# A change to a kernel

A Trainium2 kernel in raw Bass. Each change is traced through the code before it is run; then its result is given, and at the end why.

## The inputs

From the reference program:

~~~python
kernel_name = 'mk_seq_preln_d1_jaxref_r8_eccf03'
_drawn_inputs = setup_inputs
def setup_inputs(seed: int=0):
    np.random.seed(seed)
    _w = jnp.asarray
    def _L0_attn_setup():
        import jax, jax.numpy as jnp
        import numpy as np
        BATCH, SEQ, HIDDEN = (2, 512, 512)
        HEADS, HEAD_DIM, BLOCK = (32, 128, 32)
        LAYER_IDX, N_LAYERS = (1, 32)
        EPS = 1e-05
        def _decays():
            base = 1.0 / 2.0 ** (8.0 / HEADS)
            exponent = jnp.arange(HEADS, dtype=jnp.float32) + 1.0
            factor = 1.0 - LAYER_IDX / (N_LAYERS - 1 + 1e-05) + 1e-05
            slope = (base ** exponent * factor)[:, None, None]
            r = jnp.arange(BLOCK, dtype=jnp.float32) + 1.0
            q_decay = jnp.exp(-slope * r[:, None])
            k_decay = jnp.exp(-slope * (BLOCK - r)[:, None])
            diff = r[:, None] - r[None, :]
            diag = slope[None] * diff[None, None]
            diag = jnp.where(diag >= 0, -diag, -jnp.inf)
            diag_decay = jnp.exp(diag)
            block_decay = jnp.exp(-slope * BLOCK)
            return (q_decay, k_decay, diag_decay, block_decay)
        key = jax.random.key(seed)
        ks = jax.random.split(key, 5)
        s = 0.02
        return {'hidden_states': jax.random.normal(ks[0], (BATCH, SEQ, HIDDEN), jnp.float32), 'qkv_w': jax.random.normal(ks[1], (3 * HEADS * HEAD_DIM, HIDDEN), jnp.float32) * s, 'out_w': jax.random.normal(ks[2], (HIDDEN, HEADS * HEAD_DIM), jnp.float32) * s, 'gate_w': jax.random.normal(ks[3], (HEADS * HEAD_DIM, HIDDEN), jnp.float32) * s, 'norm_w': jnp.ones((HEADS * HEAD_DIM,), jnp.float32)}
    _L0_attn_in = _L0_attn_setup()
    def _L0_ffn_setup():
        import jax, jax.numpy as jnp
        import numpy as np
        TOP_K = 2
        key = jax.random.key(seed)
        k0, k1, k2 = jax.random.split(key, 3)
        B, S, D, H, E = (4, 256, 512, 512, 8)
        sc = 1.0 / np.sqrt(D).astype(np.float32)
        x = jax.random.normal(k0, (B, S, D), dtype=jnp.float32)
        W_gate = jax.random.normal(k1, (D, E), dtype=jnp.float32) * sc
        b_gate = jnp.zeros((E,), dtype=jnp.float32)
        W_e = jax.random.normal(k2, (E, D, H), dtype=jnp.float32) * sc
        b_e = jnp.zeros((E, H), dtype=jnp.float32)
        return {'x': x, 'W_gate': W_gate, 'b_gate': b_gate, 'W_e': W_e, 'b_e': b_e}
    _L0_ffn_in = _L0_ffn_setup()
    _d = {'L0_attn_hidden_states': _L0_attn_in['hidden_states'], 'L0_attn_qkv_w': _L0_attn_in['qkv_w'], 'L0_attn_out_w': _L0_attn_in['out_w'], 'L0_attn_gate_w': _L0_attn_in['gate_w'], 'L0_attn_norm_w': _L0_attn_in['norm_w'], 'L0_ffn_W_gate': _L0_ffn_in['W_gate'], 'L0_ffn_b_gate': _L0_ffn_in['b_gate'], 'L0_ffn_W_e': _L0_ffn_in['W_e'], 'L0_ffn_b_e': _L0_ffn_in['b_e']}
    _x0 = _d['L0_attn_hidden_states']
    _d['L0_attn_hidden_states'] = jax.random.normal(jax.random.fold_in(jax.random.key(seed), 1), (1, 1024, 512), dtype=_x0.dtype)
    del _x0
    return _d
def setup_inputs(seed=0):
    import zlib
    import numpy as np
    out = dict(_drawn_inputs(seed))
    spreads = {'L0_attn_norm_w': (1.0, 0.2), 'L0_ffn_b_gate': (0.0, 0.1), 'L0_ffn_b_e': (0.0, 0.1)}
    factors = {}
    for name, (base, spread) in spreads.items():
        noise = np.random.default_rng([zlib.crc32(name.encode()), seed]).standard_normal(out[name].shape)
        drawn = base * np.exp(spread * noise) if base else spread * noise
        out[name] = jnp.asarray(drawn.astype(out[name].dtype))
    for name, factor in factors.items():
        out[name] = (out[name] * factor).astype(out[name].dtype)
    return out
~~~

## The kernel

This version passes the check below. Parts that the changes do not touch are left out, as marked.

~~~python
from contextlib import ExitStack
import numpy as np
import concourse.bass as bass
from concourse import mybir
from concourse.alu_op_type import AluOpType as ALU
F32 = mybir.dt.float32
F32R = mybir.dt.float32r
ACT = mybir.ActivationFunctionType
AX_X = mybir.AxisListType.X
P = 128
TOKENS, HID = 1024, 512
HEADS, HD = 32, 128
EXPERTS, TOP_K = 8, 2
EPS = 1e-5
TILES = TOKENS // P
HC = HID // P
HALF = TOKENS // 2
WCOLS = 3 * HD + 2 * HD
V0 = 3 * HD
BANKS = 6
ORDER = [("q", 0), ("k", 0), ("q", 1), ("k", 1), ("g", 0), ("g", 1)]
COL = {"q": 0, "k": HD, "g": 2 * HD}
PIECES = BANKS * HC // TILES
MASK, QD, KD, BD, NW = 0, HD, 2 * HD, 2 * HD + 1, 2 * HD + 2
CCOLS = 2 * HD + 3
KVN = TILES - 1
LAST = HEADS + 2
FIRST = 4
class Phase:
    def __init__(self, base, reg=None):
        self.base, self.reg, self.half = base, reg, base % 2
    def times(self, n, plus=0):
        c = n * self.base + plus
        return c if self.reg is None else self.reg * (2 * n) + c
    def pair(self, n, plus=0):
        c = n * (self.base // 2) + plus
        return c if self.reg is None else self.reg * n + c
    def flags(self):
        if self.reg is not None:
            return True, True, self.half == 1, True
        g = self.base
        return 1 <= g <= HEADS, g < HEADS, self.half == 1 and 3 <= g < HEADS, g >= 2
def need(eng, semaphore, value):
    if not isinstance(value, int) or value > 0:
        eng.wait_ge(semaphore, value)
def layer(nc, x, weights, experts, head_consts, w_gate, b_gate, b_exp, tri, out):
    with ExitStack() as ctx:
        def sb(name, shape, dt=F32):
            return ctx.enter_context(nc.sbuf_tensor(name, shape, dt))
        def psum(name):
            return ctx.enter_context(nc.psum_tensor(name, [P, 512], F32))
        def sem(name):
            return ctx.enter_context(nc.semaphore(name))
        xs = sb("xs", [P, TILES, HID])
        yacc = sb("yacc", [P, TILES, HID])
        xh = sb("xh", [P, HC, TOKENS], F32R)
        xl = sb("xl", [P, HC, TOKENS], F32R)
        raw = [sb(f"raw{j}", [P, HC, WCOLS]) for j in range(2)]
        wh = [sb(f"wh{j}", [P, HC, WCOLS], F32R) for j in range(2)]
        wl = [sb(f"wl{j}", [P, HC, WCOLS], F32R) for j in range(2)]
        qT = [sb(f"qT{j}", [P, TOKENS]) for j in range(2)]
        kT = [sb(f"kT{j}", [P, TOKENS]) for j in range(2)]
        gT = [sb(f"gT{j}", [P, TOKENS]) for j in range(2)]
        qdT = [sb(f"qdT{j}", [P, TOKENS]) for j in range(2)]
        v = sb("v", [P, TILES, 2 * HD])
        cst = [sb(f"cst{j}", [P, CCOLS]) for j in range(2)]
        kn = sb("kn", [P, HD])
        pm = sb("pm", [P, P])
        kv = [sb(f"kv{j}", [P, HD]) for j in range(2)]
        sq = [sb(f"sq{j}", [P, HALF]) for j in range(2)]
        gt = [sb(f"gt{j}", [P, HALF]) for j in range(2)]
        gh = [sb(f"gh{j}", [P, TOKENS], F32R) for j in range(2)]
        gl = [sb(f"gl{j}", [P, TOKENS], F32R) for j in range(2)]
        sqacc = sb("sqacc", [P, TOKENS])
        ident = sb("ident", [P, P])
        ones = sb("ones", [P, 2])
        stats = sb("stats", [P, TILES, 6])
        mv = sb("mv", [P, TILES, 2])
        var = sb("var", [P, TILES])
        root = sb("root", [P, TILES])
        inv = sb("inv", [P, TILES])
        tmp = sb("tmp", [P, TILES])
        rstd = sb("rstd", [P, TILES])
        rs = sb("rs", [P, TILES])
        negm = sb("negm", [P, TILES])
        wgh = sb("wgh", [P, HC, P], F32R)
# ... lines 87 to 95 left out
        z, relu = gt, sq
        wg = qT[0][:, 0:HC * P].rearrange("p (c n) -> p c n", c=HC)
        lgT = qT[1][0:EXPERTS, :]
        ps_proj = [psum(f"ps_proj{j}") for j in range(2)]
        ps_vo = psum("ps_vo")
        ps_t = psum("ps_t")
        ps_s = psum("ps_s")
        ps_kv = psum("ps_kv")
        ps_o = [psum(f"ps_o{j}") for j in range(2)]
        ps_out = [ps_vo, ps_proj[0], ps_proj[1], ps_kv]
        x_in = [sem(f"x_in{t}") for t in range(TILES)]
        raw_in = [sem(f"raw_in{j}") for j in range(2)]
# ... lines 108 to 124 left out
        proj_done = sem("proj_done")
        proj_ready = sem("proj_ready")
        qd_ready = sem("qd_ready")
        v_done = sem("v_done")
        v_ready = sem("v_ready")
        t_done = sem("t_done")
        kn_ready = sem("kn_ready")
        s_done = sem("s_done")
        pm_ready = sem("pm_ready")
        kv_done = sem("kv_done")
        kv_ready = sem("kv_ready")
        o_done = sem("o_done")
# ... lines 137 to 148 left out
        logit_ready = sem("logit_ready")
        logit_turned = sem("logit_turned")
        rms_done = sem("rms_done")
        logit_done = sem("logit_done")
        routed = sem("routed")
        f_done = sem("f_done")
        z_ready = sem("z_ready")
        relu_ready = sem("relu_ready")
        f_added = sem("f_added")
        step = sem("step")
        block = ctx.enter_context(nc.Block())
        G1 = TILES // 2
        G2 = 2
        GROUPS = TILES // G2
        SCALED = 3
        SPLITS = HC * (LAST // 2)
        def expert_splits(e):
            return SPLITS + HC * (e // 2 + e % 2)
        def loop(engine):
            return nc.Fori(0, (HEADS - FIRST) // 2, engines=[engine], hint_back_edge=True)
        @block.sync
        def _(sp):
            for t in range(G1):
                sp.dma_start(xs[:, t, :], x[t * P:(t + 1) * P, :]).then_inc(x_in[t], 16)
            sp.dma_start(raw[0][:, :, :], weights[0]).then_inc(raw_in[0], 16)
            for t in range(G1, TILES):
                sp.dma_start(xs[:, t, :], x[t * P:(t + 1) * P, :]).then_inc(x_in[t], 16)
            sp.dma_start(raw[1][:, :, :], weights[1]).then_inc(raw_in[1], 16)
            sp.dma_start(bg[:, :], b_gate).then_inc(small_in, 16)
            sp.dma_start(tri_sb[:, :, :], tri).then_inc(small_in, 16)
            def phase(g):
                attend, project, goes_out, before = g.flags()
                j = g.half
                if project:
                    if before:
                        need(sp, gl_ready, g.times(2, -2))
                    sp.dma_start(cst[j][:, :], head_consts[g.times(1)]).then_inc(cst_in[j], 16)
                    need(sp, w_lo[j], g.pair(HC, HC))
                    sp.dma_start(raw[j][:, :, :], weights[g.times(1, 2)]).then_inc(raw_in[j], 16)
            for g in range(FIRST):
                phase(Phase(g))
            with loop(mybir.EngineType.SP) as r:
                phase(Phase(FIRST, r))
                phase(Phase(FIRST + 1, r))
            sp.wait_ge(o_done, 2 * (HEADS - 1))
            sp.dma_start(wg, w_gate).then_inc(small_in, 16)
            sp.wait_ge(o_done, 2 * HEADS)
            sp.dma_start(bias[0], b_exp[0].broadcast_to([P, HID])).then_inc(bias_in[0], 16)
            sp.wait_ge(w_lo[1], SPLITS)
            sp.dma_start(raw[1][:, :, 0:HID], experts[1]).then_inc(raw_in[1], 16)
            for e in range(EXPERTS):
                if e + 1 < EXPERTS:
                    need(sp, z_ready, TILES * e)
                    sp.dma_start(bias[(e + 1) % 2], b_exp[e + 1].broadcast_to([P, HID])).then_inc(bias_in[(e + 1) % 2], 16)
                if e + 2 < EXPERTS:
# ... lines 204 to 210 left out
        def _(pool):
            nc.gpsimd.memset(ident[:, :], 0.0).then_inc(ident_made, 1)
            pool.wait_ge(ident_made, 1)
            nc.gpsimd.affine_select(out=ident[:, :], in_=ident[:, :], compare_op=ALU.not_equal, fill=1.0,
                                    base=0, pattern=[[-1, P]], channel_multiplier=1).then_inc(ident_made, 1)
            nc.gpsimd.memset(ones[:, :], 1.0).then_inc(zeroed, 1)
# ... lines 217 to 224 left out
            def add_squares(g, head, k):
                pool.wait_ge(sq_ready, g.times(2, 2 * head + k + 1))
                need(pool, sq_added, g.times(2, 2 * head + k))
                cols = slice(k * HALF, (k + 1) * HALF)
                nc.gpsimd.tensor_tensor(sqacc[:, cols], sqacc[:, cols], sq[k][:, :], ALU.add).then_inc(sq_added, 1)
            def phase(g):
                attend, project, goes_out, before = g.flags()
                j = g.half
                if before:
                    add_squares(g, -2, 1)
                if project:
                    pool.wait_ge(cst_in[j], g.pair(16, 16))
                    for k in range(2):
                        pool.wait_ge(proj_ready, g.times(BANKS, 2 * k + 1))
                        cols = slice(k * HALF, (k + 1) * HALF)
                        nc.gpsimd.tensor_tensor(
                            qdT[j][:, cols].rearrange("p (c i) -> p c i", i=P),
                            qT[j][:, cols].rearrange("p (c i) -> p c i", i=P),
                            cst[j][:, QD:QD + P].unsqueeze(1).broadcast_to([P, HALF // P, P]),
                            ALU.mult).then_inc(qd_ready, 1)
                if attend:
                    add_squares(g, -1, 0)
# ... lines 247 to 253 left out
            for t in range(TILES):
                if t < SCALED:
                    pool.wait_ge(y_scaled, t + 1)
                else:
                    pool.wait_ge(rs_ready, 1)
                    nc.gpsimd.tensor_scalar(yacc[:, t, :], yacc[:, t, :], rs[:, t:t + 1], None,
# ... lines 260 to 262 left out
            for n in range(EXPERTS * TILES):
                t = n % TILES
                pool.wait_ge(relu_ready, n + 1)
                if n >= TILES:
                    pool.wait_ge(f_added, n - TILES + 1)
                else:
                    pool.wait_ge(xn_ready, TILES + t + 1)
                nc.gpsimd.tensor_tensor(xs[:, t, :], xs[:, t, :], relu[n % 2][:, :], ALU.add).then_inc(f_added, 1)
        @block.scalar
        def _(act):
            def roots(cols, count):
                act.wait_ge(var_ready, count)
                nc.scalar.activation(root[:, cols], var[:, cols], ACT.Sqrt).then_inc(root_ready, 1)
            def x_hi(n):
                t = n % TILES
                act.wait_ge(xt_done, n + 1)
                nc.scalar.activation(xh[:, :, t * P:(t + 1) * P],
                                     ps_o[n % 2][:, :].rearrange("p (c i) -> p c i", i=P),
                                     ACT.Copy).then_inc(xh_ready, 1)
            def w_hi_chunk(j, c, cols=WCOLS):
                nc.scalar.activation(wh[j][:, c, 0:cols], raw[j][:, c, 0:cols], ACT.Copy).then_inc(w_hi[j], 1)
            def phase(g):
                attend, project, goes_out, before = g.flags()
                j = g.half
                prev = 1 - j
                def squares(head, k):
                    act.wait_ge(o_done, g.times(2, 2 * head + k + 1))
                    need(act, sq_added, g.times(2, 2 * head + k - 1))
                    nc.scalar.activation(sq[k][:, :], ps_o[k][:, :], ACT.Square).then_inc(sq_ready, 1)
                def gated_hi(head, k):
                    m = (j + head) % 2
                    act.wait_ge(gt_ready, g.times(2, 2 * head + k + 1))
                    nc.scalar.activation(gh[m][:, k * HALF:(k + 1) * HALF], gt[k][:, :], ACT.Copy,
                                         scale=cst[m][:, NW:NW + 1]).then_inc(gh_ready, 1)
                for s in range(TILES):
                    if attend:
                        if s == 0:
                            act.wait_ge(cst_in[prev], g.pair(16, 16 * j))
                        act.wait_ge(t_done, g.times(TILES, s + 1 - TILES))
                        nc.scalar.activation(kn[:, :], ps_t[:, 0:HD], ACT.Copy,
                                             scale=cst[prev][:, KD:KD + 1]).then_inc(kn_ready, 1)
                    if project and j == 0 and s >= 1:
                        act.wait_ge(v_done, g.pair(TILES, s))
                        nc.scalar.activation(v[:, s - 1, :], ps_vo[:, 0:2 * HD], ACT.Silu).then_inc(v_ready, 1)
                    if g.reg is None and g.base == 0 and s == 2:
                        for t in range(G1, TILES):
                            x_hi(t)
                    if before and s == 0:
                        squares(-2, 1)
                    if before and s == 1:
                        if j == 0:
                            need(act, y_done, g.pair(TILES, -TILES))
                        gated_hi(-2, 1)
                    if attend and s == 4:
                        squares(-1, 0)
                    if attend and s == 5:
                        if goes_out:
                            act.wait_ge(y_done, g.pair(TILES, 4 - TILES))
                        gated_hi(-1, 0)
                    if project:
                        for b, (what, th) in enumerate(ORDER):
                            if (HC * b + HC - 1) // PIECES != s:
                                continue
                            act.wait_ge(proj_done, g.times(BANKS, b + 1))
                            if what == "g" and before:
                                act.wait_ge(gt_ready, g.times(2, -2))
                            dst = {"q": qT, "k": kT, "g": gT}[what][j][:, th * HALF:(th + 1) * HALF]
                            src = ps_proj[b % 2][:, :]
                            if what == "g":
                                nc.scalar.activation(dst, src, ACT.Tanh, scale=0.5).then_inc(proj_ready, 1)
                            else:
                                nc.scalar.activation(dst, src, ACT.Silu).then_inc(proj_ready, 1)
                    if s % 2 == 0 and g.times(1) is not None and (g.reg is not None or g.base + 1 < LAST):
                        if s == 0:
                            act.wait_ge(raw_in[prev], g.pair(16, 16 + 16 * j))
                            if j == 1:
                                act.wait_ge(v_done, g.pair(TILES, TILES))
                            elif before:
                                act.wait_ge(proj_done, g.times(BANKS))
                                need(act, y_done, g.pair(TILES, -TILES))
                        w_hi_chunk(prev, s // 2)
                if project and j == 0:
                    act.wait_ge(v_done, g.pair(TILES, TILES))
                    nc.scalar.activation(v[:, TILES - 1, :], ps_vo[:, 0:2 * HD], ACT.Silu).then_inc(v_ready, 1)
            roots(slice(0, G1), 1)
            act.wait_ge(raw_in[0], 16)
            for c in range(HC):
                w_hi_chunk(0, c)
                x_hi(c)
            roots(slice(G1, TILES), 2)
            for g in range(FIRST):
                phase(Phase(g))
            with loop(mybir.EngineType.Activation) as r:
                phase(Phase(FIRST, r))
                phase(Phase(FIRST + 1, r))
            for g in (HEADS, HEADS + 1):
                phase(Phase(g))
            roots(slice(0, TILES), 3)
            act.wait_ge(small_in, 3 * 16)
            nc.scalar.activation(wgh[:, :, :], wg, ACT.Copy).then_inc(wg_hi, 1)
            act.wait_ge(rs_ready, 1)
            def scale_y(t):
                nc.scalar.activation(yacc[:, t, :], yacc[:, t, :], ACT.Copy,
                                     scale=rs[:, t:t + 1]).then_inc(y_scaled, 1)
            def x2_norm(m):
                roots(slice(m * G2, (m + 1) * G2), 4 + m)
                act.wait_ge(norm_ready, m + 1)
                for t in range(m * G2, (m + 1) * G2):
                    nc.scalar.activation(yacc[:, t, :], xs[:, t, :], ACT.Identity, bias=negm[:, t:t + 1],
                                         scale=rstd[:, t:t + 1]).then_inc(xn_ready, 1)
            def logits(k):
                act.wait_ge(logit_done, k + 1)
                nc.scalar.activation(lgT[:, k * HALF:(k + 1) * HALF], ps_s[0:EXPERTS, :], ACT.Identity,
                                     bias=bg[:, :]).then_inc(logit_ready, 1)
            def weigh(e, t):
                n = TILES * e + t
                if e == 0 and t % (TILES // 2) == 0:
                    act.wait_ge(routed, 2 * t // TILES + 1)
                act.wait_ge(z_ready, n + 1)
                if n >= 2:
                    act.wait_ge(f_added, n - 1)
                nc.scalar.activation(relu[n % 2][:, :], z[n % 2][:, :], ACT.Relu,
                                     scale=route[:, e, t:t + 1]).then_inc(relu_ready, 1)
            def w_hi_expert(e, c):
                j = e % 2
                if c == 0:
                    act.wait_ge(raw_in[j], 16 * (LAST // 2 + e // 2 + e % 2))
                    if e >= 2:
                        act.wait_ge(f_done, TILES * (e - 1))
                    else:
                        act.wait_ge(y_done, TILES * HEADS // 2)
                w_hi_chunk(j, c, HID)
            for t in range(SCALED):
                scale_y(t)
# ... lines 397 to 413 left out
        def _(dve):
            links = [0]
            def link(ins):
                links[0] += 1
                ins.then_inc(step, 1)
                dve.wait_ge(step, links[0])
            def inverse_root(cols, count, dst):
                dve.wait_ge(root_ready, count)
                link(nc.vector.reciprocal(inv[:, cols], root[:, cols]))
                link(nc.vector.tensor_tensor(tmp[:, cols], inv[:, cols], inv[:, cols], ALU.mult))
                link(nc.vector.tensor_tensor(tmp[:, cols], tmp[:, cols], var[:, cols], ALU.mult))
                link(nc.vector.tensor_scalar(tmp[:, cols], tmp[:, cols], -0.5, 1.5, ALU.mult, ALU.add))
                link(nc.vector.tensor_tensor(dst[:, cols], inv[:, cols], tmp[:, cols], ALU.mult))
            def norm_stats(t):
                link(nc.vector.bn_stats(stats[:, t, :], xs[:, t, :]))
                link(nc.vector.bn_aggr(mv[:, t, :], stats[:, t, :]))
            def variances(cols):
                nc.vector.tensor_scalar(var[:, cols], mv[:, cols, 1], EPS, None, ALU.add).then_inc(var_ready, 1)
            def normalise(cols, count):
                inverse_root(cols, count, rstd)
                for t in range(cols.start, cols.stop):
                    nc.vector.tensor_scalar(yacc[:, t, :], xs[:, t, :], mv[:, t, 0:1], rstd[:, t:t + 1],
                                            ALU.subtract, ALU.mult).then_inc(xn_ready, 1)
            def x_lo(n):
                t = n % TILES
                dve.wait_ge(xh_ready, n + 1)
                cols = slice(t * P, (t + 1) * P)
                nc.vector.tensor_tensor(xl[:, :, cols], ps_o[n % 2][:, :].rearrange("p (c i) -> p c i", i=P),
                                        xh[:, :, cols].bitcast(F32), ALU.subtract).then_inc(xl_ready, 1)
            def w_lo_chunk(j, c, count, cols=WCOLS):
                dve.wait_ge(w_hi[j], count)
                nc.vector.tensor_tensor(wl[j][:, c, 0:cols], raw[j][:, c, 0:cols],
                                        wh[j][:, c, 0:cols].bitcast(F32), ALU.subtract).then_inc(w_lo[j], 1)
            def phase(g):
                attend, project, goes_out, before = g.flags()
                j = g.half
                prev = 1 - j
                def gated(head, k):
                    m = (j + head) % 2
                    dve.wait_ge(sq_ready, g.times(2, 2 * head + k + 1))
                    dve.wait_ge(proj_ready, g.times(BANKS, BANKS * head + 5 + k))
                    nc.vector.scalar_tensor_tensor(gt[k][:, :], gT[m][:, k * HALF:(k + 1) * HALF], 1.0,
                                                   ps_o[k][:, :], ALU.add, ALU.mult).then_inc(gt_ready, 1)
                def gated_lo(head, k):
                    m = (j + head) % 2
                    cols = slice(k * HALF, (k + 1) * HALF)
                    dve.wait_ge(gh_ready, g.times(2, 2 * head + k + 1))
                    nc.vector.scalar_tensor_tensor(gl[m][:, cols], gt[k][:, :], cst[m][:, NW:NW + 1],
                                                   gh[m][:, cols].bitcast(F32),
                                                   ALU.mult, ALU.subtract).then_inc(gl_ready, 1)
                def add_y(t):
                    if g.reg is None and g.base == 3 and t == 0:
                        dve.wait_ge(yacc_zeroed, 1)
                    dve.wait_ge(y_done, g.pair(TILES, t + 1 - TILES))
                    nc.vector.tensor_tensor(yacc[:, t, :], yacc[:, t, :], ps_vo[:, :], ALU.add).then_inc(y_added, 1)
                for s in range(TILES):
                    if attend:
                        if s == 0:
                            dve.wait_ge(cst_in[prev], g.pair(16, 16 * j))
                        dve.wait_ge(s_done, g.times(TILES, s + 1 - TILES))
                        nc.vector.tensor_tensor(pm[:, :], ps_s[:, 0:P], cst[prev][:, MASK:MASK + P],
                                                ALU.mult).then_inc(pm_ready, 1)
                    if goes_out and s >= 1:
                        add_y(s - 1)
                    if before and s == 0:
                        gated(-2, 1)
                    if attend and s == 4:
                        gated(-1, 0)
                    if before and s == 1:
                        gated_lo(-2, 1)
                    if attend and s == 5:
                        gated_lo(-1, 0)
                    if attend and s < KVN:
                        dve.wait_ge(kv_done, g.times(KVN, s + 1 - KVN))
                        if s == 0:
                            nc.vector.tensor_copy(kv[1][:, :], ps_kv[:, 0:HD]).then_inc(kv_ready, 1)
                        else:
                            dve.wait_ge(kv_ready, g.times(KVN, s - KVN))
                            nc.vector.scalar_tensor_tensor(kv[(s + 1) % 2][:, :], kv[s % 2][:, :],
                                                           cst[prev][:, BD:BD + 1], ps_kv[:, 0:HD],
                                                           ALU.mult, ALU.add).then_inc(kv_ready, 1)
                    if s % 2 == 1 and (g.reg is not None or g.base + 1 < LAST):
                        c = s // 2
                        w_lo_chunk(prev, c, g.pair(HC, c + 1 + HC * j))
                if goes_out:
                    add_y(TILES - 1)
            first, second = slice(0, G1), slice(G1, TILES)
            for t in range(G1):
                dve.wait_ge(x_in[t], 16)
# ... lines 503 to 515 left out
            with loop(mybir.EngineType.DVE) as r:
                phase(Phase(FIRST, r))
                phase(Phase(FIRST + 1, r))
            for g in (HEADS, HEADS + 1):
                phase(Phase(g))
            dve.wait_ge(rms_done, 1)
# ... lines 522 to 528 left out
            def x2(t):
                dve.wait_ge(y_done, TILES * (HEADS // 2 - 1) + t + 1)
                dve.wait_ge(y_based, t + 1)
                nc.vector.scalar_tensor_tensor(xs[:, t, :], ps_out[t % 4][:, :], rs[:, t:t + 1], xs[:, t, :],
                                               ALU.mult, ALU.add).then_inc(x2_ready, 1)
                dve.wait_ge(x2_ready, t + 1)
# ... lines 535 to 550 left out
            def add_bias(e, t):
                n = TILES * e + t
                if t == 0:
                    dve.wait_ge(bias_in[e % 2], 16 * (e // 2 + 1))
                dve.wait_ge(f_done, n + 1)
                if n >= 2:
                    dve.wait_ge(relu_ready, n - 1)
                nc.vector.tensor_tensor(z[n % 2][:, :], ps_out[n % 4][:, :], bias[e % 2],
                                        ALU.add).then_inc(z_ready, 1)
            def w_lo_expert(e, c):
                w_lo_chunk(e % 2, c, expert_splits(e) - HC + c + 1, HID)
            for m in range(GROUPS):
                cols = slice(m * G2, (m + 1) * G2)
                for t in range(cols.start, cols.stop):
                    x2(t)
# ... lines 566 to 585 left out
            for e in range(1, EXPERTS):
                for t in range(TILES):
                    if t % 2 == 1 and e + 1 < EXPERTS:
                        w_lo_expert(e + 1, t // 2)
                    add_bias(e, t)
        @block.tensor
        def _(pe):
            def three(ps, stat, mov, first, last):
                nc.tensor.matmul(ps, stat[0], mov[1], start=first, stop=False)
                nc.tensor.matmul(ps, stat[0], mov[0], start=False, stop=False)
                return nc.tensor.matmul(ps, stat[1], mov[0], start=False, stop=last)
            def transpose_x(n):
                t = n % TILES
                pe.wait_ge(xn_ready, n + 1)
                if n >= 2:
                    pe.wait_ge(xl_ready, n - 1)
                for c in range(HC):
                    last = nc.tensor.transpose(ps_o[n % 2][:, c * P:(c + 1) * P],
                                               yacc[:, t, c * P:(c + 1) * P], ident[:, :])
                last.then_inc(xt_done, 1)
            def phase(g):
                attend, project, goes_out, before = g.flags()
                j = g.half
                prev = 1 - j
                for s in range(TILES):
                    tile = slice(s * P, (s + 1) * P)
                    if g.reg is None and g.base == 0 and s == 2:
                        for t in range(G1, TILES):
                            transpose_x(t)
                    if attend:
                        if s % 4 == 0:
                            pe.wait_ge(proj_ready, g.times(BANKS, s // 2 + 2 - BANKS))
                        need(pe, kn_ready, g.times(TILES, s - TILES))
                        nc.tensor.transpose(ps_t[:, 0:HD], kT[prev][:, tile], ident[:, :]).then_inc(t_done, 1)
                        need(pe, pm_ready, g.times(TILES, s - TILES))
                        nc.tensor.matmul(ps_s[:, 0:P], kT[prev][:, tile], qT[prev][:, tile],
                                         start=True, stop=True).then_inc(s_done, 1)
                    if project:
                        for n in range(PIECES * s, PIECES * (s + 1)):
                            b, c = n // HC, n % HC
                            what, th = ORDER[b]
                            if g.reg is None and g.base == 0 and c == 0 and b in (0, 2):
                                pe.wait_ge(xl_ready, G1 if b == 0 else TILES)
                            if b == 0:
                                pe.wait_ge(w_lo[j], g.pair(HC, c + 1))
                            if c == 0:
                                need(pe, proj_ready, g.times(BANKS, b - 1))
                            w = slice(COL[what], COL[what] + HD)
                            x0 = slice(th * HALF, (th + 1) * HALF)
                            last = three(ps_proj[b % 2][:, :], (wh[j][:, c, w], wl[j][:, c, w]),
                                         (xh[:, c, x0], xl[:, c, x0]), c == 0, c == HC - 1)
                            if c == HC - 1:
                                last.then_inc(proj_done, 1)
                    if attend:
                        vs = v[:, s, prev * HD:(prev + 1) * HD]
                        if s < KVN:
                            pe.wait_ge(kn_ready, g.times(TILES, s + 1 - TILES))
                            need(pe, kv_ready, g.times(KVN, s - KVN))
                            if s == 1 and j == 1:
                                pe.wait_ge(v_ready, g.pair(TILES, TILES))
                            nc.tensor.matmul(ps_kv[:, 0:HD], kn[:, :], vs, start=True, stop=True).then_inc(kv_done, 1)
                        o = ps_o[s // 4][:, (s % 4) * P:(s % 4 + 1) * P]
                        if s % 4 == 0:
                            need(pe, gt_ready, g.times(2, s // 4 - 3))
                        pe.wait_ge(pm_ready, g.times(TILES, s + 1 - TILES))
                        last = nc.tensor.matmul(o, vs, pm[:, :], start=True, stop=s == 0)
                        if s:
                            pe.wait_ge(kv_ready, g.times(KVN, s - KVN))
                            if s in (1, 4):
                                pe.wait_ge(qd_ready, g.times(2, s // 4 - 1))
                            last = nc.tensor.matmul(o, kv[s % 2][:, :], qdT[prev][:, tile], start=False, stop=True)
                        if s % 4 == 3:
                            last.then_inc(o_done, 1)
                    if project and j == 0:
                        if s == 0:
                            pe.wait_ge(w_lo[0], g.pair(HC, HC))
                            need(pe, y_added, g.pair(TILES, -TILES))
                        else:
                            pe.wait_ge(v_ready, g.pair(TILES, s))
                        for c in range(HC):
                            w = slice(V0, V0 + 2 * HD)
                            last = three(ps_vo[:, 0:2 * HD], (xh[:, c, tile], xl[:, c, tile]),
                                         (wh[0][:, c, w], wl[0][:, c, w]), c == 0, c == HC - 1)
                        last.then_inc(v_done, 1)
                    if goes_out:
                        if s == 0:
                            pe.wait_ge(w_lo[1], g.pair(HC, HC))
                            if project:
                                pe.wait_ge(v_ready, g.pair(TILES, TILES))
                        else:
                            pe.wait_ge(y_added, g.pair(TILES, s - TILES))
                        if s % 4 == 0:
                            pe.wait_ge(gl_ready, g.times(2, s // 4 - 3))
                        for m in range(2):
                            w = slice(V0, V0 + 2 * HD)
                            last = three(ps_vo[:, :].rearrange("p (a b) -> p a b", a=2),
                                         (gh[m][:, tile], gl[m][:, tile]),
                                         (wh[1][:, 2 * m:2 * m + 2, w], wl[1][:, 2 * m:2 * m + 2, w]),
                                         m == 0, m == 1)
                        last.then_inc(y_done, 1)
            pe.wait_ge(ident_made, 2)
            for t in range(G1):
                transpose_x(t)
            for g in range(FIRST):
                phase(Phase(g))
            with loop(mybir.EngineType.PE) as r:
                phase(Phase(FIRST, r))
                phase(Phase(FIRST + 1, r))
            phase(Phase(HEADS))
            def out_tile(t):
                if t == 0:
                    pe.wait_ge(w_lo[1], SPLITS)
                    pe.wait_ge(kv_ready, KVN * HEADS)
                if t % 4 == 0:
                    pe.wait_ge(gl_ready, 2 * HEADS - 1 + t // 4)
                if t >= 4:
                    pe.wait_ge(x2_ready, t - 3)
                tile = slice(t * P, (t + 1) * P)
                w = slice(V0, V0 + 2 * HD)
                for m in range(2):
                    last = three(ps_out[t % 4][:, :].rearrange("p (a b) -> p a b", a=2),
                                 (gh[m][:, tile], gl[m][:, tile]),
                                 (wh[1][:, 2 * m:2 * m + 2, w], wl[1][:, 2 * m:2 * m + 2, w]), m == 0, m == 1)
                last.then_inc(y_done, 1)
            for t in range(2):
                out_tile(t)
            pe.wait_ge(sq_added, 2 * HEADS)
            pe.wait_ge(zeroed, 2)
            pe.wait_ge(kn_ready, HEADS * TILES)
            for t in range(TILES):
                last = nc.tensor.matmul(ps_t[:, 2 * t:2 * t + 2], sqacc[:, t * P:(t + 1) * P], ones[:, :],
                                        start=True, stop=True)
            last.then_inc(rms_done, 1)
            for t in range(2, TILES):
                out_tile(t)
            def expert_tile(e, t):
                n = TILES * e + t
                if t == 0:
                    pe.wait_ge(w_lo[e % 2], expert_splits(e))
                if e == 0:
                    pe.wait_ge(xl_ready, TILES + t + 1)
                if n < 4:
                    pe.wait_ge(x2_ready, TILES - 3 + n)
                else:
                    pe.wait_ge(z_ready, n - 3)
                for c in range(HC):
                    tile = slice(t * P, (t + 1) * P)
                    last = three(ps_out[n % 4][:, :], (xh[:, c, tile], xl[:, c, tile]),
                                 (wh[e % 2][:, c, 0:HID], wl[e % 2][:, c, 0:HID]), c == 0, c == HC - 1)
                last.then_inc(f_done, 1)
            def logits(k):
                if k == 0:
                    pe.wait_ge(wg_lo, 1)
                    pe.wait_ge(pm_ready, HEADS * TILES)
                pe.wait_ge(xl_ready, TILES + (k + 1) * TILES // 2)
                if k:
                    pe.wait_ge(logit_ready, k)
                half = slice(k * HALF, (k + 1) * HALF)
                for c in range(HC):
                    last = three(ps_s[:, :], (wgh[:, c, :], wgl[:, c, :]), (xh[:, c, half], xl[:, c, half]),
                                 c == 0, c == HC - 1)
                last.then_inc(logit_done, 1)
            def turn_logits(k):
                pe.wait_ge(logit_ready, k + 1)
                if k:
                    pe.wait_ge(routed, k)
                for m in range(TILES // 2):
                    last = nc.tensor.transpose(ps_t[:, EXPERTS * m:EXPERTS * (m + 1)],
                                               lgT[:, k * HALF + m * P:k * HALF + (m + 1) * P],
                                               ident[0:EXPERTS, 0:EXPERTS])
                last.then_inc(logit_turned, 1)
            for t in range(4):
                transpose_x(TILES + t)
            expert_tile(0, 0)
            transpose_x(TILES + 4)
            expert_tile(0, 1)
            transpose_x(TILES + 5)
            logits(0)
            transpose_x(TILES + 6)
            expert_tile(0, 2)
            transpose_x(TILES + 7)
            turn_logits(0)
            for t in (3, 4, 5):
                expert_tile(0, t)
            logits(1)
            expert_tile(0, 6)
            turn_logits(1)
            expert_tile(0, 7)
            for e in range(1, EXPERTS):
                for t in range(TILES):
                    expert_tile(e, t)
def head_constants():
    layer_idx, n_layers = 1, 32
    base = 1.0 / 2.0 ** (8.0 / HEADS)
    factor = 1.0 - layer_idx / (n_layers - 1 + 1e-05) + 1e-05
    slope = (base ** (np.arange(HEADS) + 1.0) * factor)[:, None, None]
    r = np.arange(P) + 1.0
    diff = r[None, :] - r[:, None]
    mask = np.where(diff >= 0, np.exp(-slope * np.maximum(diff, 0)), 0.0)
    qd = np.broadcast_to(np.exp(-slope * r), (HEADS, P, P))
    kd = np.exp(-slope * (P - r)[:, None])
    bd = np.broadcast_to(np.exp(-slope * P), (HEADS, P, 1))
    return np.concatenate([mask, qd, kd, bd], axis=2).astype(np.float32)
def kernel(**inputs):
    import concourse.bacc as bacc
# ... lines 791 to 793 left out
    def transposed(w):
        return w.T.reshape(HC, P, -1).transpose(1, 0, 2)
    qkv = a["attn_qkv_w"].reshape(HEADS, 3, HD, HID)
    gate = a["attn_gate_w"].reshape(HEADS, HD, HID)
    out_w = a["attn_out_w"]
    weights = np.zeros((LAST, P, HC, WCOLS), np.float32)
    for g in range(LAST):
        if g < HEADS:
            weights[g, :, :, 0:HD] = transposed(qkv[g, 0])
            weights[g, :, :, HD:2 * HD] = transposed(qkv[g, 1])
# ... lines 804 to 827 left out
    aps = [nc.dram_tensor(k, val.shape, F32, kind="ExternalInput").ap() for k, val in arrays.items()]
    out = nc.dram_tensor("out", (TOKENS, HID), F32, kind="ExternalOutput").ap()
# ... lines 830 to 833 left out
~~~

## The check

Each version is built for the chip and then run in the instruction-level simulator with its race detector on. The run must end, and the outputs must be finite and agree with the reference within bounds. A version can fail by a data race, a semaphore race, a deadlock, NaN or inf, wrong values, a read of memory that it has not written, or a refusal by the build. The simulator fills memory that was never written with NaN and refuses most reads of bytes that still belong to an earlier tile. The race detector takes semaphore waits and drains, with what follows from them, as order. Queue order serves between TensorE's matmuls and transposes, except in the row-tile case below; on another engine it does not order a compute instruction's write after an earlier compute instruction's read, whatever the distance. It also counts as data races, when nothing orders them, two engines on one PSUM bank and 32-partition quadrant, reads included; two matmuls from different row tiles of one tiling mode into one bank and quadrant; and two Pool instructions in which different Q7 cores both read or both write the same 16 partitions, the cores being counted from each operand's start partition. A wait on an engine's compute instruction covers its earlier compute instructions. Most reads of SBUF or PSUM bytes last written under another tensor's name are refused, padding included.

## Change 1, to the kernel above

~~~diff
--- before.py
+++ after.py
@@ -64,8 +64,8 @@
         qdT = [sb(f"qdT{j}", [P, TOKENS]) for j in range(2)]
         v = sb("v", [P, TILES, 2 * HD])
         cst = [sb(f"cst{j}", [P, CCOLS]) for j in range(2)]
-        kn = sb("kn", [P, HD])
-        pm = sb("pm", [P, P])
+        kn_sb = sb("kn", [P, HD])
+        pm_sb = sb("pm", [P, P])
         kv = [sb(f"kv{j}", [P, HD]) for j in range(2)]
         sq = [sb(f"sq{j}", [P, HALF]) for j in range(2)]
         gt = [sb(f"gt{j}", [P, HALF]) for j in range(2)]
@@ -164,6 +164,9 @@
         SPLITS = HC * (LAST // 2)
         def expert_splits(e):
             return SPLITS + HC * (e // 2 + e % 2)
+        def chunk_buffers(project):
+            own = (ps_t, ps_s, kn_sb, pm_sb)
+            return [own] if project else [own, (ps_proj[0], ps_proj[1], kT[0][:, 0:HD], kT[0][:, HD:HD + P])]
         def loop(engine):
             return nc.Fori(0, (HEADS - FIRST) // 2, engines=[engine], hint_back_edge=True)
         @block.sync
@@ -299,7 +302,9 @@
                         if s == 0:
                             act.wait_ge(cst_in[prev], g.pair(16, 16 * j))
                         act.wait_ge(t_done, g.times(TILES, s + 1 - TILES))
-                        nc.scalar.activation(kn[:, :], ps_t[:, 0:HD], ACT.Copy,
+                        turns = chunk_buffers(project)
+                        pst, _, kn, _ = turns[s % len(turns)]
+                        nc.scalar.activation(kn[:, :], pst[:, 0:HD], ACT.Copy,
                                              scale=cst[prev][:, KD:KD + 1]).then_inc(kn_ready, 1)
                     if project and j == 0 and s >= 1:
                         act.wait_ge(v_done, g.pair(TILES, s))
@@ -347,8 +352,10 @@
             roots(slice(0, G1), 1)
             act.wait_ge(raw_in[0], 16)
             for c in range(HC):
-                w_hi_chunk(0, c)
                 x_hi(c)
+                if c != 1:
+                    w_hi_chunk(0, max(c - 1, 0))
+            w_hi_chunk(0, HC - 1)
             roots(slice(G1, TILES), 2)
             for g in range(FIRST):
                 phase(Phase(g))
@@ -471,7 +478,9 @@
                         if s == 0:
                             dve.wait_ge(cst_in[prev], g.pair(16, 16 * j))
                         dve.wait_ge(s_done, g.times(TILES, s + 1 - TILES))
-                        nc.vector.tensor_tensor(pm[:, :], ps_s[:, 0:P], cst[prev][:, MASK:MASK + P],
+                        turns = chunk_buffers(project)
+                        _, pss, _, pm = turns[s % len(turns)]
+                        nc.vector.tensor_tensor(pm[:, :], pss[:, 0:P], cst[prev][:, MASK:MASK + P],
                                                 ALU.mult).then_inc(pm_ready, 1)
                     if goes_out and s >= 1:
                         add_y(s - 1)
@@ -607,19 +616,33 @@
                 attend, project, goes_out, before = g.flags()
                 j = g.half
                 prev = 1 - j
+                turns = chunk_buffers(project)
+                def scores(s):
+                    pst, pss = turns[s % len(turns)][0:2]
+                    if s == 1 and not project:
+                        pe.wait_ge(proj_ready, BANKS * HEADS)
+                    cols = slice(s * P, (s + 1) * P)
+                    used = max(s + 1 - len(turns), 0) - TILES
+                    need(pe, kn_ready, g.times(TILES, used))
+                    nc.tensor.transpose(pst[:, 0:HD], kT[prev][:, cols], ident[:, :]).then_inc(t_done, 1)
+                    need(pe, pm_ready, g.times(TILES, used))
+                    nc.tensor.matmul(pss[:, 0:P], kT[prev][:, cols], qT[prev][:, cols],
+                                     start=True, stop=True).then_inc(s_done, 1)
                 for s in range(TILES):
                     tile = slice(s * P, (s + 1) * P)
+                    kn, pm = turns[s % len(turns)][2:4]
                     if g.reg is None and g.base == 0 and s == 2:
                         for t in range(G1, TILES):
                             transpose_x(t)
                     if attend:
                         if s % 4 == 0:
                             pe.wait_ge(proj_ready, g.times(BANKS, s // 2 + 2 - BANKS))
-                        need(pe, kn_ready, g.times(TILES, s - TILES))
-                        nc.tensor.transpose(ps_t[:, 0:HD], kT[prev][:, tile], ident[:, :]).then_inc(t_done, 1)
-                        need(pe, pm_ready, g.times(TILES, s - TILES))
-                        nc.tensor.matmul(ps_s[:, 0:P], kT[prev][:, tile], qT[prev][:, tile],
-                                         start=True, stop=True).then_inc(s_done, 1)
+                        if project:
+                            scores(s)
+                        else:
+                            for ahead in ((0, 1) if s == 0 else (s + 1,)):
+                                if ahead < TILES:
+                                    scores(ahead)
                     if project:
                         for n in range(PIECES * s, PIECES * (s + 1)):
                             b, c = n // HC, n % HC
@@ -696,6 +719,8 @@
                 if t == 0:
                     pe.wait_ge(w_lo[1], SPLITS)
                     pe.wait_ge(kv_ready, KVN * HEADS)
+                    pe.wait_ge(kn_ready, TILES * HEADS)
+                    pe.wait_ge(pm_ready, TILES * HEADS)
                 if t % 4 == 0:
                     pe.wait_ge(gl_ready, 2 * HEADS - 1 + t // 4)
                 if t >= 4:
@@ -716,7 +741,7 @@
                 last = nc.tensor.matmul(ps_t[:, 2 * t:2 * t + 2], sqacc[:, t * P:(t + 1) * P], ones[:, :],
                                         start=True, stop=True)
             last.then_inc(rms_done, 1)
-            for t in range(2, TILES):
+            for t in range(2, TILES - 1):
                 out_tile(t)
             def expert_tile(e, t):
                 n = TILES * e + t
@@ -754,7 +779,10 @@
                                                lgT[:, k * HALF + m * P:k * HALF + (m + 1) * P],
                                                ident[0:EXPERTS, 0:EXPERTS])
                 last.then_inc(logit_turned, 1)
-            for t in range(4):
+            for t in range(2):
+                transpose_x(TILES + t)
+            out_tile(TILES - 1)
+            for t in range(2, 4):
                 transpose_x(TILES + t)
             expert_tile(0, 0)
             transpose_x(TILES + 4)
~~~

### Trace

1. The diff, in order.
 - `kn`/`pm` become `kn_sb`/`pm_sb`; the strings are unchanged.
 - `chunk_buffers(project)` gives one buffer set, or two when not projecting. The second is `ps_proj[0]`, `ps_proj[1]`, `kT[0][:, 0:128]`, `kT[0][:, 128:256]`.
 - ScalarE's kn copy picks its source and destination by `s % len(turns)`.
 - ScalarE's prologue reorders `x_hi` and `w_hi_chunk`.
 - VectorE's pm product picks buffers the same way.
 - TensorE's transpose and score matmul move into `scores`, one chunk ahead when not projecting.
 - `out_tile(0)` gains waits on `kn_ready` and `pm_ready`.
 - `out_tile(7)` moves behind `transpose_x(8)` and `transpose_x(9)`.

2. Names and operands. `kn`, `pm` in each `phase` are now locals, assigned before use; of the buffers, `scores` binds only `pst` and `pss`. Slicing an AP such as `kT[0][:, 0:HD]` again with `[:, :]` is plain AP slicing. Operands stay F32; ScalarE and VectorE read PSUM and write SBUF, and both `kn` and `pm` start at partition 0. Both written halves of `kT[0]` are read under the tensor name `kT[0]`. No allocation was added.

3. Which phases use two sets? `attend and not project` holds only for g = 32: `1 <= 32 <= 32` and not `32 < 32`. There j = 0 and prev = 1, so keys and queries come from `kT[1]`, `qT[1]`. Loop phases have `project` true, hence one set, and `used = s + 1 - 1 - 8 = s - 8`, the old value. Phase 33 does not attend.

4. Are `ps_proj[0/1]` free at g = 32? Their last fills are banks 4 and 5 of g = 31, read by ScalarE's Tanh. `if s == 1 and not project: pe.wait_ge(proj_ready, BANKS * HEADS)` waits for 192, all of those reads. ScalarE issues the last at s = 7 of phase 31, which depends on nothing in g = 32. Chunk 0 uses `ps_t`/`ps_s` and has waited 6*32 - 4 = 188, which covers q and k of the first half. Chunks 4 to 7 need the second half; 192 covers them too.

5. PSUM reuse at g = 32, with t/s counts starting at 248.
 - `scores(0)`: used = -8, so both waits are 248; chunk 7 of g = 31 has been read.
 - `scores(1)`: also 248, plus 192 from step 4.
 - `scores(2)`, issued in trip 1: used = -7, waits 249; chunk 0, the former user of `ps_t`/`ps_s`, is done.
 - `scores(4)`: 251, so chunk 2 is done.
 - `scores(7)`, trip 6: 254, so chunks 0 to 5 are done, chunk 5 being the same bank's user.
 The separate `kn_ready` and `pm_ready` waits precede the respective writes, so neither bank is written while its reader runs.

6. SBUF reuse: can ScalarE overwrite `kn` before TensorE reads it? For chunk 2 ScalarE waits `t_done` 251. That transpose is issued in trip 1, after trip 0's kv matmul, and a wait covers the engine's earlier instructions. Chunk 3's transpose is in trip 2, after trip 1's matmul. Chunk 7's is in trip 6, after trip 5's. The same holds for `pm` by `s_done`. Chunk 0's write to `kn_sb` follows `t_done` 249, behind all of g = 31. The two-deep buffers are ordered.

7. First write into `kT[0]`. Its previous readers are TensorE's transposes and scores of head 30 in g = 31, all before `scores(1)`, covered by `t_done` 250 and `s_done` 250. VectorE's write over ScalarE's old data follows TensorE's `proj_ready` waits, then `s_done`. The two new writes have disjoint columns. The reads are guarded by `kn_ready` 250 and `pm_ready` 250.

8. Could running ahead deadlock? Trip s asks for kn and pm of chunk s - 1 at most before the o matmul of chunk s. Their producers wait on transposes and scores already issued and, at s = 0, on `cst_in[1]`, whose load belongs to g = 31. ScalarE at s = 4 waits `o_done` 63, which comes from trip 3; `scores(5)` in trip 4 asks kn_ready 252, chunk 3, already passed. At s = 5 ScalarE waits `gt_ready`, which VectorE feeds at its s = 4 after pm(4). No cycle.

9. After g = 32, who touches `kT[0]`? Chunk 7's kn goes to `kT[0][:, 0:128]`, and no kv matmul reads it since `s < KVN` is false, so `o_done` 64 does not cover that ScalarE write. SP writes `bias[0]` after `o_done` 64, and `bias` is defined in a left-out line. If it occupied `kT[0]` columns 0:128, two writes would be unordered. The printed aliases are `wg` on `qT[0]` and `lgT` on `qT[1]` only. The choice of 64 for bias, against 62 for `wg`, points to a buffer live through g = 32, which `kT[0]` was not. This stays a residual doubt.

10. Tail PSUM. `out_tile(1)` writes `ps_proj[0]` and `out_tile(2)` writes `ps_proj[1]`. `out_tile(0)` waits `kn_ready` 256 and `pm_ready` 256, all their reads. The rms matmuls into `ps_t` keep `kn_ready` 256, and `logits(0)` keeps `pm_ready` 256.

11. Prologue order: x0, w0, x1, x2, w1, x3, w2, w3. All four chunks are split once, in order. x2 needs `transpose_x(2)`, hence `xl_ready` 1; x3 needs `xl_ready` 2. VectorE's order is left out. x_lo(0) waits for x0 and x_lo(1) for x1, both issued before x2. It runs through. The old order already made w_hi(3) depend on x_lo(0).

12. `out_tile(7)` behind two transposes. `transpose_x(8)`, `(9)` wait `xn_ready` 9 and 10, from ScalarE's `x2_norm(0)`, which needs x2(0) and x2(1), hence out tiles 0 and 1 only. `out_tile(7)` then waits `x2_ready` 4, for bank `ps_kv`, which needs out_tile(3). `transpose_x(10)` still follows. `w_hi_expert(1, 0)` waits `y_done` 128; ScalarE's order is left out, and a cycle would need that call before `x2_norm(0)`. Expert 1 is used long after, so nothing printed suggests it. Tile 7's y_done is still the last and 8th, so x2's counts hold.

13. Weighing. Every printed access of the double-buffered phase is closed. The riskiest new access is TensorE's `scores(1)` writing the projection banks, closed by `pe.wait_ge(proj_ready, BANKS * HEADS)`; their reuse is closed by the two waits in `out_tile(0)`. The unread chunk-7 kn write is exposed only if an unseen alias shares `kT[0]`, which would be a data race. The forecast is a pass.

Verdict before the run: it passes the check (chance of passing: 70 in 100).

### Result

The version passed the check.

## Why change 1 passed

A near version failed with a data race:

~~~text
PsumBankConflict: PSUM bank conflict (core 0): PE WRITE(ps_t) and the earlier Activation READ(ps_t) both use PSUM bank 3, partitions 0-31, and nothing orders them: the earlier instruction is Activation instruction #831 and engine PE is only synchronized with Activation instructions through #828.
Prior Instruction I-937 : ACT Activation wait:S[t_done]>=R[Activation_tmp_934] out=[dt.float32@kn_set:[[128, 128], [1, 128]]] in=[dt.float32@ps_t_set:[[512, 128], [1, 128]], 0, dt.float32@cst0_set+256:[[259, 128], [1, 1]], 0] func=ActivationFunctionType.Copy  update:S[kn_ready]++1
[cut]
~~~

From that version to this one:

~~~diff
--- before.py
+++ after.py
@@ -305,6 +305,4 @@
                         turns = chunk_buffers(project)
                         pst, _, kn, _ = turns[s % len(turns)]
-                        if not project:
-                            need(act, kv_done, g.times(KVN, s - 1 - KVN))
                         nc.scalar.activation(kn[:, :], pst[:, 0:HD], ACT.Copy,
                                              scale=cst[prev][:, KD:KD + 1]).then_inc(kn_ready, 1)
@@ -622,10 +620,11 @@
                 def scores(s):
                     pst, pss = turns[s % len(turns)][0:2]
-                    if s == 4 and not project:
-                        pe.wait_ge(proj_ready, g.times(BANKS, 4 - BANKS))
+                    if s == 1 and not project:
+                        pe.wait_ge(proj_ready, BANKS * HEADS)
                     cols = slice(s * P, (s + 1) * P)
-                    need(pe, kn_ready, g.times(TILES, s + 1 - len(turns) - TILES))
+                    used = max(s + 1 - len(turns), 0) - TILES
+                    need(pe, kn_ready, g.times(TILES, used))
                     nc.tensor.transpose(pst[:, 0:HD], kT[prev][:, cols], ident[:, :]).then_inc(t_done, 1)
-                    need(pe, pm_ready, g.times(TILES, s + 1 - len(turns) - TILES))
+                    need(pe, pm_ready, g.times(TILES, used))
                     nc.tensor.matmul(pss[:, 0:P], kT[prev][:, cols], qT[prev][:, cols],
                                      start=True, stop=True).then_inc(s_done, 1)
@@ -721,4 +720,6 @@
                     pe.wait_ge(w_lo[1], SPLITS)
                     pe.wait_ge(kv_ready, KVN * HEADS)
+                    pe.wait_ge(kn_ready, TILES * HEADS)
+                    pe.wait_ge(pm_ready, TILES * HEADS)
                 if t % 4 == 0:
                     pe.wait_ge(gl_ready, 2 * HEADS - 1 + t // 4)
~~~

The new phase could most easily break at its entry. `chunk_buffers(project)` returns two sets only at g = 32, but the previous user of `ps_t` is chunk 7 of g = 31, which still uses one set. `used = max(s + 1 - len(turns), 0) - TILES` gives -8 for chunk 0, so `scores(0)` waits for `kn_ready` 248.

The near version had `s + 1 - len(turns) - TILES`, which is -9, so it waited for 247. Its message fits: the reader takes its scale from `cst0`, so it belongs to an odd phase, and it reads `ps_t`. After kn of chunk 6, ScalarE issues the Tanh of b = 4, one `w_hi_chunk`, then kn of chunk 7: #828 to #831. The TensorE writer is not named; it is likely `scores(0)`.

The rule comes from the message and the check, and the PSUM page agrees: two engines on one bank and quadrant need an order.

Two further changes close likely races at the entry and the exit of that phase, neither reported by the run. Without `BANKS * HEADS`, `scores(1)` could write `ps_proj[1]` beside the b = 5 Tanh. Without `kn_ready` 256, `out_tile(1)` could write `ps_proj[0]` beside chunk 7's kn read. The removed `kv_done` wait was redundant, as `t_done` covers the earlier kv matmul.

On a chip. No chip run of this version is shown, and a pass in the simulator leaves that open.

The trace in hindsight. The forecast was right. Step 5 decided it, with 248 for `scores(0)`, the value the near version missed by one; steps 4 and 10 close the other two bank reuses.

Step 8 is false in "asks for kn and pm of chunk s - 1 at most before the o matmul of chunk s". That bound fits `scores(s + 1)` only; the kv matmul and the o matmul of trip s wait for kn and pm of chunk s. Those waits need `scores(s)`, already issued, so no cycle follows.

Step 9 is false in "The printed aliases are `wg` on `qT[0]` and `lgT` on `qT[1]` only": `z, relu = gt, sq` and `ps_out` are printed aliases too. None of them shares `kT[0]`, so its doubt is unchanged.

Step 9 guessed about `bias`, and steps 11 and 12 rested on left-out VectorE and ScalarE orders. The pass settles these doubts for the simulator: no race on `kT[0]` and no deadlock was reported.

To carry over. When a change gives one phase more buffer sets than the phase before it, recompute the reuse wait for the first chunks against the previous phase's last user of each buffer, and check the last chunk's reader against the next writer.
